# A change to a kernel

A Trainium2 kernel in raw Bass. Each change is traced through the code before it is run; then its result is given, and at the end why.

## The inputs

From the reference program:

~~~python
kernel_name = 'mk_seq_preln_d2_jaxref_r8_2b5cf1'
~~~

The reference program's inputs, by name, type and shape:

~~~text
L0_attn_x: float32 [1, 2048, 128]
L0_attn_wq: float32 [128, 1024]
L0_attn_wk: float32 [128, 1024]
L0_attn_wv: float32 [128, 1024]
L0_attn_wo: float32 [1024, 128]
L0_attn_ws1: float32 [128, 32]
L0_attn_bs1: float32 [32]
L0_attn_ws2: float32 [32, 1]
L0_attn_bs2: float32 [1]
L0_ffn_q_proj_w: float32 [128, 128]
L0_ffn_router_w: float32 [48, 128]
L0_ffn_aux_keys: float32 [512, 128]
L0_ffn_aux_values: float32 [512, 128]
L0_ffn_reliability_mask: float32 [512]
L0_ffn_unc_w1: float32 [32, 128]
L0_ffn_unc_b1: float32 [32]
L0_ffn_unc_w2: float32 [1, 32]
L0_ffn_unc_b2: float32 [1]
L0_ffn_gate_w1: float32 []
L0_ffn_gate_bias: float32 []
L1_attn_Wq: float32 [128, 128]
L1_attn_bq: float32 [128]
L1_attn_Wk: float32 [128, 128]
L1_attn_bk: float32 [128]
L1_attn_Wv: float32 [128, 128]
L1_attn_bv: float32 [128]
L1_attn_Wo: float32 [128, 128]
L1_attn_bo: float32 [128]
L1_ffn_alpha: float32 []
L1_ffn_w_gate: float32 [128, 8]
L1_ffn_b_gate: float32 [8]
L1_ffn_W1m: float32 [128, 512]
L1_ffn_b1m: float32 [512]
L1_ffn_W2m: float32 [512, 128]
L1_ffn_b2m: float32 [128]
L1_ffn_W1e: float32 [8, 128, 512]
L1_ffn_b1e: float32 [8, 512]
L1_ffn_W2e: float32 [8, 512, 128]
L1_ffn_b2e: float32 [8, 128]
~~~

## The kernel

This version passes the check below. Parts that the changes do not touch are left out, as marked.

~~~python
from contextlib import ExitStack
import numpy as np
import concourse.bass as bass
from concourse import mybir
F32 = mybir.dt.float32
BF16 = mybir.dt.bfloat16
F32R = mybir.dt.float32r
U32 = mybir.dt.uint32
ACT = mybir.ActivationFunctionType
ALU = mybir.AluOpType
AX_X = mybir.AxisListType.X
P = 128
N = 2048
D = 128
NT = N // P
BANK = 512
NC = N // BANK
TPB = BANK // P
# ... lines 19 to 25 left out
H1, HD1 = 16, 8
PARTS = 2
QROWS = PARTS * PARTS * HD1
KROWS = QROWS + PARTS
HALFP = P // 2
# ... lines 31 to 36 left out
def ln_block(nc, m, tag, first=False):
    with ExitStack() as ctx:
# ... lines 39 to 50 left out
        def _(sp):
# ... lines 52 to 54 left out
        def _(dve):
# ... lines 56 to 60 left out
            def variances(half, steps):
                own = slice(half * HALF, (half + 1) * HALF)
# ... lines 63 to 67 left out
            def invert(half):
                own = slice(half * HALF, (half + 1) * HALF)
# ... lines 70 to 86 left out
        def _(pool):
# ... lines 88 to 92 left out
        def _(act):
            for half in range(2):
                own = slice(half * HALF, (half + 1) * HALF)
                act.wait_ge(variance_steps, (2 * HALF + 1, 4 * HALF + 2)[half])
                nc.scalar.activation(m.std[:, own], m.rstd[:, own], ACT.Sqrt).then_inc(std_ready, 1)
            for c in range(NC):
                act.wait_ge(turned, c + 1)
                nc.scalar.activation(m.xnT[:, c * BANK:(c + 1) * BANK], m.psum[:, c, :], ACT.Copy)
        @block.tensor
        def _(pe):
            def keep_clock():
                nc.tensor.matmul(m.psum[:, NC, 0:P], m.ident[:, :], m.ones[:, :], start=True, stop=True)
            for step in range(2, 3 * HALF, 2):
                pe.wait_ge(variance_steps, step)
                keep_clock()
            for _ in range(FILLERS):
                keep_clock()
            for c in range(NC):
                pe.wait_ge(xn_ready, (TPB - 1) * (c + 1))
                pe.wait_ge(xn_pool_ready, c + 1)
                for i in range(TPB):
                    t = TPB * c + i
                    mm = nc.tensor.transpose(m.psum[:, c, i * P:(i + 1) * P], m.xn[:, t * D:(t + 1) * D], m.ident[:, :])
                mm.then_inc(turned, 1)
def setup_block(nc, m, a):
    with ExitStack() as ctx:
# ... lines 119 to 122 left out
        def _(sp):
            for half in range(2):
                own = slice(half * NT // 2, (half + 1) * NT // 2)
# ... lines 126 to 134 left out
        def _(dve):
# ... lines 136 to 140 left out
        def _(pool):
            nc.gpsimd.memset(m.ident[:, :], 0.0).then_inc(zeroed, 1)
# ... lines 143 to 152 left out
            nc.gpsimd.affine_select(out=m.ident[:, :], in_=m.ident[:, :], compare_op=ALU.not_equal, fill=1.0,
# ... lines 154 to 156 left out
            for part in range(2):
                for g0 in (0, P // 2):
                    rows = slice(g0, g0 + P // 2)
                    pool.wait_ge(patterned, 2 + 2 * (2 * part + g0 // (P // 2)))
                    i, w = m.split_ident[rows, part, :], m.split_mask[rows, part, :]
                    nc.gpsimd.affine_select(out=i, in_=i, compare_op=ALU.not_equal, fill=1.0,
                                            base=part * P // 2, pattern=[[-1, P]], channel_multiplier=1).then_inc(patterned, 1)
                    nc.gpsimd.affine_select(out=w, in_=w, compare_op=ALU.is_ge, fill=MASKED,
                                            base=part * P // 2, pattern=[[-1, P]], channel_multiplier=1).then_inc(patterned, 1)
def attn0_block(nc, m, a, loads):
    SCALE = HD0 ** -0.5
    TW = 3 * P
    with ExitStack() as ctx:
        def sb(name, shape, dt=F32):
            return ctx.enter_context(nc.sbuf_tensor(name, shape, dt))
        def sem(name):
            return ctx.enter_context(nc.semaphore(name))
# ... lines 174 to 196 left out
        low_ready = sem("low_ready")
# ... lines 198 to 200 left out
        v_ready, v_saved = sem("v_ready"), sem("v_saved")
# ... lines 202 to 223 left out
        def _(sp):
# ... lines 225 to 234 left out
            for r in range(0, LAST):
                for b in range(2):
                    sp.wait_ge(v_ready, r * 2 * NC + (b + 1) * NC)
# ... lines 238 to 243 left out
        def _(pe):
            nc.tensor.matmul(m.psum[0:UH, HIDDEN_B, 0:1], m.ws1[:, :], m.xnT[:, 0:1], start=True, stop=True).then_inc(score_hidden, 1)
# ... lines 246 to 249 left out
            def project(b, c, what, bank):
                if what == "v":
                    for i in range(TPB):
                        t = TPB * c + i
                        mm = nc.tensor.matmul(m.psum[:, bank, i * P:(i + 1) * P], m.xnT[:, t * P:(t + 1) * P],
                                              w_cur[:, b, 2, :], start=True, stop=True)
                    mm.then_inc(v_ready, 1)
                elif what == "q":
                    nc.tensor.matmul(m.psum[:, bank, :], w_cur[:, b, 0, :], m.xnT[:, c * BANK:(c + 1) * BANK],
                                     start=True, stop=True).then_inc(q_ready, 1)
                else:
                    nc.tensor.matmul(m.psum[:, bank, :], w_cur[:, b, 1, :], m.xnT[:, c * BANK:(c + 1) * BANK],
                                     start=True, stop=True).then_inc(k_ready, 1)
            def step(r, i, more=True):
                if i < ROUND or more:
# ... lines 265 to 271 left out
                    half = [slice(j * HD0, (j + 1) * HD0) for j in range(2)]
# ... lines 273 to 276 left out
                    for part in range(2):
                        for j in range(2):
                            mm = nc.tensor.matmul(m.psum[:, bank + j, 0:P], m.split_ident[half[j], part, :],
                                                  m.split_mask[half[j], part, :], start=False, stop=(part == 1))
                    mm.then_inc(scores_ready, 1)
                if job(i, more) and job(i, more)[1:] == (0, "q"):
                    q = job(i, more)[0]
                    pe.wait_ge(w_loaded[q % 2], (r + q // 2) * 48 + 48)
                    pe.wait_ge(v_saved, r * 2 * NC + q * NC)
                    project_globals(q % 2, J_B)
                w = i - 2
                if 0 <= w < ROUND or (w >= ROUND and more):
# ... lines 289 to 291 left out
                    for j in range(3):
                        mm = nc.tensor.transpose(m.psum[:, T_B, j * P:(j + 1) * P], pr[:, w % 4, j * P:(j + 1) * P],
                                                 m.ident[:, :])
                    mm.then_inc(pt_ready, 1)
                w = i - 3
                if 0 <= w < ROUND or (w >= ROUND and more):
                    b, s = w // NT % 2, w % NT
                    if s == 0:
                        pe.wait_ge(v_saved, r * 2 * NC + (w // NT + 1) * NC)
# ... lines 301 to 319 left out
                if job(i, more):
# ... lines 321 to 323 left out
                    elif what == "q":
                        pe.wait_ge(v_saved, r * 2 * NC + q * NC + c)
# ... lines 326 to 331 left out
            for c in range(NC):
# ... lines 333 to 338 left out
                if c >= 1:
                    pe.wait_ge(v_saved, c)
# ... lines 341 to 356 left out
        def _(dve):
            dve.sem_inc(y_added, 1)
            nc.vector.tensor_scalar(ws2r[:, :], m.ones[0:UH, :], m.ws2[:, 0:1], None, ALU.mult).then_inc(ws2_spread, 1)
            nc.vector.tensor_copy(gtok[:, 0:G0], m.xnT[:, 0:G0]).then_inc(token_copied, 1)
            nc.vector.tensor_copy(gtok[:, G0:2 * G0], m.xnT[:, 0:G0]).then_inc(token_copied, 1)
            def choose_token():
# ... lines 363 to 365 left out
                nc.vector.tensor_scalar(gate_m[:, :], gate_s[:, :], F32_LOW, None, ALU.is_lt).then_inc(low_ready, 1)
                dve.wait_ge(low_ready, 1)
                dve.wait_ge(token_copied, 2)
                for j in range(2):
                    nc.vector.copy_predicated(gtok[:, j * G0:j * G0 + 1], gate_m[:, :], m.xnT[:, G0:G0 + 1])\
# ... lines 371 to 384 left out
            def save_values(r, q, c, bank):
                dve.wait_ge(v_ready, r * 2 * NC + q * NC + c + 1)
                src = m.psum[:, bank, :].rearrange("p (t k) -> p t k", t=TPB)
                for j in range(2):
                    h = slice(j * HD0, (j + 1) * HD0)
                    mm = nc.vector.tensor_copy(vz[:, q % 2, j, TPB * c:TPB * (c + 1), h], src[:, :, h])
                mm.then_inc(v_saved, 1)
            def step(r, i, more=True):
# ... lines 393 to 418 left out
                if i % TPB == TPB - 1 and i > LAG:
# ... lines 420 to 422 left out
                    xg = m.x[:, g % NC * BANK:(g % NC + 1) * BANK]
# ... lines 424 to 439 left out
        def _(act):
            act.wait_ge(score_hidden, 1)
            nc.scalar.activation(gate_h[:, :], m.psum[0:UH, HIDDEN_B, 0:1], ACT.Gelu, bias=m.bs1[:, 0:1]).then_inc(score_gelu, 1)
            def save_queries(r, q, c):
                act.wait_ge(q_ready, r * 2 * NC + q * NC + c + 1)
                nc.scalar.activation(qs[:, q % 2, c * BANK:(c + 1) * BANK], m.psum[:, J_B, :],
                                     ACT.Copy, scale=SCALE).then_inc(q_saved, 1)
            def step(r, i, more=True):
# ... lines 448 to 462 left out
                if 0 <= w < ROUND or (w >= ROUND and more):
                    act.wait_ge(o_ready, r * ROUND + w + 1)
                    nc.scalar.activation(oT[:, w % 4, :], m.psum[:, O_B, 0:P], ACT.Copy).then_inc(o_saved, 1)
# ... lines 466 to 475 left out
        def _(pool):
            for p in range(0, PAIRS):
                for w in range(NT):
                    pool.wait_ge(rtotal_ready, p * NT + w + 1)
                    for cols, r in ((slice(0, 2 * P), slice(0, 2)), (slice(2 * P, 2 * WL), slice(2, 4))):
                        prw = pr[:, w % 4, cols].rearrange("p (j c) -> p j c", j=2)
# ... lines 482 to 484 left out
def memory_block(nc, m, a):
    REPLACED = -3e38
    REL_ROW = P // 2
    with ExitStack() as ctx:
        def sb(name, shape, dt=F32):
            return ctx.enter_context(nc.sbuf_tensor(name, shape, dt))
        def sem(name):
            return ctx.enter_context(nc.semaphore(name))
# ... lines 493 to 496 left out
        h1T = sb("h1T", [P, BANK])
# ... lines 498 to 526 left out
        def _(pe):
            nc.tensor.transpose(m.psum[:, 5, 0:P], m.qpT[:, :], m.ident[:, :]).then_inc(product_ready, 1)
            for c in range(NC):
                mm = nc.tensor.matmul(m.psum[c * UH:(c + 1) * UH, 4, :], m.uw1T[:, :], m.xnT[:, c * BANK:(c + 1) * BANK],
# ... lines 531 to 536 left out
            for c in range(NC):
                nc.tensor.matmul(m.psum[0:RD, c, :], routed[:, :], m.xnT[:, c * BANK:(c + 1) * BANK],
# ... lines 539 to 541 left out
            for s in range(NT + 3):
# ... lines 543 to 560 left out
                if 0 <= t < NT:
# ... lines 562 to 564 left out
                    for i in range(NKEY // P):
                        mm = nc.tensor.transpose(m.psum[:, 2 + t % 2, i * P:(i + 1) * P], wt[:, t % 2, i * P:(i + 1) * P],
                                                 m.ident[:, :])
# ... lines 568 to 580 left out
        def _(sp):
# ... lines 582 to 584 left out
        def _(pool):
# ... lines 586 to 591 left out
            for i, g0 in enumerate((0, HALFP)):
                edge = slice(g0 + QROWS, g0 + HALFP)
# ... lines 594 to 603 left out
        def _(dve):
# ... lines 605 to 609 left out
            for c in range(NC):
                dve.wait_ge(rq_ready, c + 2)
                nc.vector.tensor_copy(rqT[0:RD, c * BANK:(c + 1) * BANK], m.psum[0:RD, c, :]).then_inc(rq_saved, 1)
# ... lines 613 to 650 left out
                if 0 <= t < NT:
                    if t == 0:
                        dve.wait_ge(gate_ready, 1)
                    dve.wait_ge(wsum_ready, t + 1)
                    nc.vector.tensor_scalar(coef[:, t:t + 1], coef[:, t:t + 1], gate[:, t:t + 1], None, ALU.mult).then_inc(coef_ready, 1)
                t = s - 4
                if 0 <= t < NT:
                    dve.wait_ge(coef_ready, t + 1)
                    dve.wait_ge(agg_ready, t + 1)
                    dve.wait_ge(x_added, 1)
                    xt = m.x[:, t * D:(t + 1) * D]
                    nc.vector.scalar_tensor_tensor(xt, m.psum[:, 6 + t % 2, 0:D], coef[:, t:t + 1], xt,
                                                   ALU.mult, ALU.add).then_inc(y_added, 1)
                if s == 1:
                    gates()
        @block.scalar
        def _(act):
            act.wait_ge(product_ready, 1)
            nc.scalar.activation(qp[:, :], m.psum[:, 5, 0:P], ACT.Copy).then_inc(product_saved, 1)
            act.wait_ge(product_ready, 2)
            nc.scalar.activation(routed[:, :], m.psum[:, 6, 0:RD], ACT.Copy).then_inc(product_saved, 1)
            act.wait_ge(h1_ready, 1)
            nc.scalar.activation(h1T[:, :], m.psum[:, 4, :], ACT.Gelu, bias=m.ub1[:, 0:1]).then_inc(h1_saved, 1)
            def save_scores(t):
                act.wait_ge(sc_ready, t + 1)
                if t >= 4:
                    act.wait_ge(replaced, t - 3)
                nc.scalar.activation(sc[:, t % 4, :], m.psum[:, t % 2, :], ACT.Copy).then_inc(sc_saved, 1)
            save_scores(0)
            save_scores(1)
            act.wait_ge(var_ready, NT)
            nc.scalar.activation(logvar[:, :], mv[:, :, 1], ACT.Ln, bias=m.ones[:, 0:1], accum_out=logvar_sum[:, :])\
                .then_inc(logvar_ready, 1)
            act.wait_ge(learned_ready, 1)
            nc.scalar.activation(learned[:, :].rearrange("p (c i) -> p c i", i=TPB),
                                 m.psum[:, 5, 0:NT].rearrange("p (i c) -> p c i", c=NC), ACT.Sigmoid, bias=m.ub2[:, 0:1]).then_inc(sigmoid_ready, 1)
            for s in range(NT + 1):
                if s < NT:
                    act.wait_ge(nbest_ready, s + 1)
                    if s >= 2:
                        act.wait_ge(wt_ready, s - 1)
                    nc.scalar.activation(ex[:, s % 2, :], sc[:, s % 4, :], ACT.Exp, bias=nbest[:, s:s + 1]).then_inc(ex_ready, 1)
                if s == 1:
                    act.wait_ge(gate_step, 5)
                    nc.scalar.activation(gate[:, :], gate[:, :], ACT.Sigmoid, scale=m.gw[:, 0:1], bias=m.gb[:, 0:1])\
                        .then_inc(gate_ready, 1)
                t = s - 1
                if 0 <= t < NT:
                    act.wait_ge(wT_ready, t + 1)
                    if t >= 2:
                        act.wait_ge(agg_ready, t - 1)
                    nc.scalar.activation(wT[:, t % 2, :], m.psum[:, 2 + t % 2, :], ACT.Copy).then_inc(wT_saved, 1)
                if s + 2 < NT:
                    save_scores(s + 2)
def load_first(m, sp, u):
    i, c = 1 - u // NC, u % NC
    cols = slice(c * BANK, (c + 1) * BANK)
    sp.wait_ge(m.stored[u % 2], 16 * (u // 2 + 1))
    for j in range(PARTS):
        part = slice(HALFP + j * PARTS * HD1, HALFP + (j + 1) * PARTS * HD1)
        if i:
            sp.dma_start(m.kf[part, 0, cols].bitcast(F32), m.k_parts[:, 0:HD1, cols]).then_inc(m.first_k, 16)
        else:
            q = m.q_parts[j, 0:HD1, cols].rearrange("(o d) n -> o d n", o=1).broadcast_to([PARTS, HD1, BANK])
            sp.dma_start(m.qf[part, 0, cols].bitcast(F32), q).then_inc(m.first_q[c], 16)
def project1_block(nc, m, a):
    with ExitStack() as ctx:
        def sb(name, shape, dt=F32):
            return ctx.enter_context(nc.sbuf_tensor(name, shape, dt))
        def sem(name):
            return ctx.enter_context(nc.semaphore(name))
        wsw = sb("wsw", [P, 2, P])
        direct = sb("direct", [P, 2, BANK])
        partner = sb("partner", [P, 2, BANK])
        rot = sb("rot", [P, 3, BANK])
        parts = m.parts
        swapped = sem("swapped")
        qk_ready, partner_ready = sem("qk_ready"), sem("partner_ready")
        rot_ready, high_ready, low_ready = sem("rot_ready"), sem("high_ready"), sem("part_low_ready")
        v_ready, v_saved = sem("v1_ready"), sem("v1_saved")
        block = ctx.enter_context(nc.Block())
        weights, biases, biases_sw = (m.wqT, m.wkT), (m.bq, m.bk), (m.bqs, m.bks)
        JOBS = 2 * NC
        @block.tensor
        def _(pe):
            pe.wait_ge(swapped, 4)
            for u in range(JOBS):
                i, c = 1 - u // NC, u % NC
                if u >= 3:
                    pe.wait_ge(partner_ready, u - 2)
                rhs = m.xnT[:, c * BANK:(c + 1) * BANK]
                nc.tensor.matmul(m.psum[:, 2 * (u % 3), :], weights[i][:, :], rhs, start=True, stop=True)
                nc.tensor.matmul(m.psum[:, 2 * (u % 3) + 1, :], wsw[:, i, :], rhs, start=True, stop=True).then_inc(qk_ready, 1)
            for c in range(NC):
                if c >= 2:
                    pe.wait_ge(v_saved, c - 1)
                for i in range(TPB):
                    t = c * TPB + i
                    mm = nc.tensor.matmul(m.psum[:, 6 + c % 2, i * P:(i + 1) * P], m.xnT[:, t * P:(t + 1) * P], m.wvT[:, :],
                                          start=True, stop=True)
                mm.then_inc(v_ready, 1)
        @block.vector
        def _(dve):
            for i in range(2):
                src = weights[i][:, :].rearrange("p (f two) -> p f two", two=2)
                dst = wsw[:, i, :].rearrange("p (f two) -> p f two", two=2)
                for k in range(2):
                    nc.vector.tensor_copy(dst[:, :, k], src[:, :, 1 - k]).then_inc(swapped, 1)
            for u in range(JOBS):
                i, c = 1 - u // NC, u % NC
                dve.wait_ge(qk_ready, u + 1)
                if u >= 2:
                    dve.wait_ge(rot_ready, u - 1)
                cols = slice(c * BANK, (c + 1) * BANK)
                nc.vector.scalar_tensor_tensor(direct[:, u % 2, :], m.psum[:, 2 * (u % 3), :], biases[i][:, 0:1],
                                               m.cos[:, cols], ALU.add, ALU.mult)
                nc.vector.scalar_tensor_tensor(partner[:, u % 2, :], m.psum[:, 2 * (u % 3) + 1, :], biases_sw[i][:, 0:1],
                                               m.sin[:, cols], ALU.add, ALU.mult).then_inc(partner_ready, 1)
                dve.wait_ge(partner_ready, u + 1)
                if u >= 3:
                    dve.wait_ge(low_ready, u - 2)
                nc.vector.tensor_tensor(rot[:, u % 3, :], direct[:, u % 2, :], partner[:, u % 2, :], ALU.add).then_inc(rot_ready, 1)
        @block.scalar
        def _(act):
            for u in range(JOBS):
                i, c = 1 - u // NC, u % NC
                act.wait_ge(rot_ready, u + 1)
                nc.scalar.activation(parts[:, i, 0, c * BANK:(c + 1) * BANK], rot[:, u % 3, :], ACT.Copy).then_inc(high_ready, 1)
            for c in range(NC):
                act.wait_ge(v_ready, c + 1)
                nc.scalar.activation(m.v1[:, c * TPB:(c + 1) * TPB, :].rearrange("p t d -> p (t d)"), m.psum[:, 6 + c % 2, :],
                                     ACT.Copy).then_inc(v_saved, 1)
        @block.gpsimd
        def _(pool):
            for u in range(JOBS):
                i, c = 1 - u // NC, u % NC
                pool.wait_ge(high_ready, u + 1)
                cols = slice(c * BANK, (c + 1) * BANK)
                nc.gpsimd.tensor_tensor(parts[:, i, 1, cols], rot[:, u % 3, :], parts[:, i, 0, cols].bitcast(F32),
                                        ALU.subtract).then_inc(low_ready, 1)
        @block.sync
        def _(sp):
            for u in range(JOBS):
                i, c = 1 - u // NC, u % NC
                cols = slice(c * BANK, (c + 1) * BANK)
                sp.wait_ge(low_ready, u + 1)
                sp.dma_start((m.q_parts, m.k_parts)[i].rearrange("s r n -> r s n")[:, :, cols],
                             parts[:, i, :, cols].bitcast(F32)).then_inc(m.stored[u % 2], 16)
                if u >= 1:
                    load_first(m, sp, u - 1)
def attn1_block(nc, m, a, loads):
    SCALE = HD1 ** -0.5
    with ExitStack() as ctx:
        def sb(name, shape, dt=F32):
            return ctx.enter_context(nc.sbuf_tensor(name, shape, dt))
        def sem(name):
            return ctx.enter_context(nc.semaphore(name))
        SLOTS = 2
        VB = 3
        qf, kf = m.qf, m.kf
        vx = sb("vx", [P, VB, NT, VCOLS])
        pb = sb("pb", [P, 3, NC, BANK])
        rowmax = sb("rowmax", [P, 2, NT, 2])
        nfull = sb("nfull", [P, NT])
        nparts = sb("nparts", [P, PARTS * NT], F32R)
        nT = sb("nT", [PARTS * NT, P], F32R)
        acc = sb("acc", [P, BANK])
        rlast = sb("rlast", [P, NT])
        rows_loaded = [sem(f"rows_loaded{b}") for b in range(SLOTS)]
        scores_loaded = [sem(f"scores_loaded{b}") for b in range(SLOTS)]
        vx_zeroed, vx_ready = sem("vx_zeroed"), sem("vx_ready")
        rows_ready, rows_reduced = sem("rows_ready"), sem("rows_reduced")
        nmax_ready, nhigh_ready, nparts_ready = sem("nmax_ready"), sem("nhigh_ready"), sem("nparts_ready")
        nT_ready, nT_saved, max_rows_loaded = sem("nT_ready"), sem("nT_saved"), sem("max_rows_loaded")
        st_ready, exp_ready, av_done = sem("st_ready"), sem("exp1_ready"), sem("av_done")
        acc_saved, att_moved = sem("acc_saved"), sem("att_moved")
        x_biased, inverted, divided = sem("x_biased"), sem("inverted"), sem("divided")
        o_ready, x_added = sem("o1_ready"), sem("o1_added")
        last_ready, rlast_ready, x_final = sem("last_ready"), sem("rlast_ready"), sem("x_final")
        stats_ready, moments_ready, var_ready = sem("stats3_ready"), sem("moments3_ready"), sem("var3_ready")
        std_ready, rstd_ready = sem("std3_ready"), sem("rstd3_ready")
        xn_ready, xn_pool_ready, turned = sem("xn3_ready"), sem("xn3_pool_ready"), sem("turned3")
        main_loaded = sem("main_loaded")
        block = ctx.enter_context(nc.Block())
        M_B, A_B = 0, 6
        MAXIMA = (0, 1, 2, 3)
        TURNING = (4, 5, 7)
        UNITS = NT * NC
        HALVES = 2 * NT
        HALF_B = BANK // 2
        LEAD = 12
        STEPS = H1 * NT
        LOAD = 16 * 2 * PARTS
        UNITS_OF_CHUNK = TPB * NC
# ... lines 845 to 850 stand in the diff
        mv = m.moments[:, :].rearrange("p (t c) -> p t c", c=2)
        halves = m.psum[:, :, :].rearrange("p b (i c) -> p (b i) c", i=2)
        FIRST_HALF = (0, 8, 12, 4)
        def last_out(t):
            return halves[:, FIRST_HALF[t // TPB] + t % TPB, :]
        SCORES, ROWS = slice(0, HALFP), slice(HALFP, P)
        def slot(h):
            return h % SLOTS
        bank_of, freed_by = {}, {}
        last_reader = {bank: None for bank in TURNING}
        def take(use, ring, reader, count):
            bank = ring[len(bank_of) % len(ring)]
            bank_of[use], freed_by[use] = bank, last_reader.get(bank, (rows_reduced, H1 * HALVES))
            last_reader[bank] = (reader, count)
        take(("max", 0), TURNING, nT_saved, 1)
        for s in range(STEPS):
            for c in range(NC):
                take((s, c), TURNING if s < STEPS - NT else TURNING + MAXIMA[0:2], exp_ready, s * NC + c + 1)
                if s % NT == NT - 2 and c == 1 and s // NT + 1 < H1:
                    take(("max", s // NT + 1), TURNING, nT_saved, s // NT + 2)
        @block.sync
        def _(sp):
            def load(h, half, loaded):
                b = slot(h)
                hd = slice(h * HD1, (h + 1) * HD1)
                for j in range(PARTS):
                    part = slice(half.start + j * PARTS * HD1, half.start + (j + 1) * PARTS * HD1)
                    q = m.q_parts[j, hd, :].rearrange("(o d) n -> o d n", o=1).broadcast_to([PARTS, HD1, N])
                    sp.dma_start(qf[part, b, :].bitcast(F32), q).then_inc(loaded[b], 16)
                    sp.dma_start(kf[part, b, :].bitcast(F32), m.k_parts[:, hd, :]).then_inc(loaded[b], 16)
            def load_rows(h):
                if h >= SLOTS:
                    sp.wait_ge(rows_reduced, (h - SLOTS + 1) * HALVES)
                load(h, ROWS, rows_loaded)
            def load_scores(h):
                if h >= SLOTS:
                    sp.wait_ge(av_done, (h - SLOTS + 1) * NT)
                load(h, SCORES, scores_loaded)
            def max_rows(h):
                b = slot(h)
                sp.wait_ge(nT_saved, h + 1)
                for j in range(PARTS):
                    sp.dma_start(qf[QROWS + j:QROWS + j + 1, b, :].bitcast(F32),
                                 nT[j * NT:(j + 1) * NT, :].bitcast(F32)).then_inc(max_rows_loaded, 16)
            def move_sums(h):
                sp.wait_ge(acc_saved, h + 1)
                for c in range(NC):
                    for dst, r in ((m.sumsT, c * VCOLS), (m.attT, c * VCOLS + HD1)):
                        sp.dma_start(dst[h * HD1:(h + 1) * HD1, c * BANK:(c + 1) * BANK], acc[r:r + HD1, :]).then_inc(att_moved, 16)
            sp.wait_ge(m.stored[0], 16 * NC)
            load_first(m, sp, 2 * NC - 1)
            load_rows(1)
            load_scores(0)
            max_rows(0)
            load_rows(2)
            load_scores(1)
            for h in range(H1 - 1):
                max_rows(h + 1)
                if h + 3 < H1:
                    load_rows(h + 3)
                if h + 2 < H1:
                    load_scores(h + 2)
                move_sums(h)
                if h == 0:
                    for dst, src in loads:
                        sp.dma_start(dst, src, allow_slow_non_contiguous=True).then_inc(main_loaded, 16)
            sp.wait_ge(att_moved, (H1 - 1) * MOVES)
            sp.wait_ge(main_loaded, 16 * len(loads))
        @block.tensor
        def _(pe):
            def rows(g, n):
                t, c, u = n // NC, n % NC, n // 2
                b = slot(g)
                if n == 0 and g == 0:
                    pe.wait_ge(m.first_k, 16 * PARTS * NC)
                if g == 0 and n % UNITS_OF_CHUNK == 0:
                    pe.wait_ge(m.first_q[n // UNITS_OF_CHUNK], 16 * PARTS)
                if n == 0 and g:
                    pe.wait_ge(rows_loaded[b], (g // SLOTS + b) * LOAD)
                if n % 2 == 0 and g * HALVES + u >= 2:
                    pe.wait_ge(rows_reduced, g * HALVES + u - 1)
                mm = nc.tensor.matmul(m.psum[:, M_B + (u % 2) * 2 + n % 2, :], qf[ROWS, b, t * P:(t + 1) * P],
                                      kf[ROWS, b, c * BANK:(c + 1) * BANK], start=True, stop=True)
                if n % 2:
                    mm.then_inc(rows_ready, 1)
            def free_bank(use):
                if freed_by[use]:
                    reader, count = freed_by[use]
                    pe.wait_ge(reader, count)
                return bank_of[use]
            def turn_max(g):
                bank = free_bank(("max", g))
                pe.wait_ge(nparts_ready, g + 1)
                nc.tensor.transpose(m.psum[0:PARTS * NT, bank, 0:P], nparts[:, :].bitcast(F32), m.ident[:, :]).then_inc(nT_ready, 1)
            def weigh(h, t, part):
                if part == 0:
                    pe.wait_ge(exp_ready, h * UNITS + (t + 1) * NC)
                    if t == 0:
# ... lines 949 to 960 stand in the diff
                b = slot(h)
                if t == 0:
                    pe.wait_ge(scores_loaded[b], (h // SLOTS + 1) * LOAD)
                    pe.wait_ge(max_rows_loaded, (h + 1) * 32)
                def scores(c):
                    bank = free_bank((s, c))
                    nc.tensor.matmul(m.psum[:, bank, :], kf[SCORES, b, t * P:(t + 1) * P],
                                     qf[SCORES, b, c * BANK:(c + 1) * BANK], start=True, stop=True).then_inc(st_ready, 1)
                for c in range(NC):
                    n = UNITS + LEAD + s * NC + c
                    if c != 1:
                        scores(c)
                    if n < H1 * UNITS:
                        rows(n // UNITS, n % UNITS)
                    if c == 1:
                        scores(c)
                        if s >= 2:
                            weigh((s - 2) // NT, (s - 2) % NT, 0)
                        if t == NT - 2 and h + 1 < H1:
                            turn_max(h + 1)
                    if c == NC - 1 and s >= 2:
                        weigh((s - 2) // NT, (s - 2) % NT, 1)
            def project_heads(c):
                if c == 0:
                    pe.wait_ge(rows_reduced, H1 * HALVES)
                pe.wait_ge(divided, c + 1)
                if c >= 2:
                    pe.wait_ge(x_added, c - 1)
                for i in range(TPB):
                    t = c * TPB + i
                    mm = nc.tensor.matmul(m.psum[:, OUT_B[c % 2], i * P:(i + 1) * P], m.attT[0:MOVED, t * P:(t + 1) * P],
                                          m.woT[0:MOVED, :], start=True, stop=True)
                mm.then_inc(o_ready, 1)
            def project_last(c):
                if c == 0:
                    pe.wait_ge(acc_saved, H1)
                if FIRST_HALF[c] // 2 in OUT_B:
                    pe.wait_ge(x_added, NC)
                rows_of = slice(c * VCOLS, (c + 1) * VCOLS)
                for i in range(TPB):
                    mm = nc.tensor.matmul(last_out(c * TPB + i)[:, 0:D + 1], acc[rows_of, i * P:(i + 1) * P],
                                          m.wo_last[rows_of, :], start=True, stop=True)
                mm.then_inc(last_ready, 1)
            def turn():
                pe.wait_ge(x_final, HALF)
                for step in range(2, 2 * HALF, 2):
                    pe.wait_ge(stats_ready, step)
                    nc.tensor.matmul(m.psum[:, 0, 0:P], m.ident[:, :], m.ones[:, :], start=True, stop=True)
                for _ in range(FILLERS):
                    nc.tensor.matmul(m.psum[:, 0, 0:P], m.ident[:, :], m.ones[:, :], start=True, stop=True)
                for c in range(NC):
                    pe.wait_ge(xn_ready, (TPB - 1) * (c + 1))
                    pe.wait_ge(xn_pool_ready, c + 1)
                    bank = FIRST_HALF[c] // 2
                    for i in range(TPB):
                        t = TPB * c + i
                        mm = nc.tensor.transpose(m.psum[:, bank, i * P:(i + 1) * P], m.xn[:, t * D:(t + 1) * D], m.ident[:, :])
# ... lines 1018 to 1031 stand in the diff
            weigh(H1 - 1, NT - 2, 1)
            project_heads(0)
            weigh(H1 - 1, NT - 1, 0)
            weigh(H1 - 1, NT - 1, 1)
            project_heads(1)
            project_heads(2)
            project_last(0)
            project_heads(3)
            for c in range(1, NC):
                project_last(c)
            turn()
        @block.vector
        def _(dve):
            def reduce_rows(v):
                g, u = v // HALVES, v % HALVES
                dve.wait_ge(rows_ready, v + 1)
                nc.vector.tensor_reduce(rowmax[:, g % 2, u // 2, u % 2:u % 2 + 1],
                                        m.psum[:, M_B + (u % 2) * 2:M_B + (u % 2) * 2 + 2, :].rearrange("p b c -> p (b c)"),
                                        AX_X, ALU.max).then_inc(rows_reduced, 1)
            def save_maxima(g):
                dve.wait_ge(rows_reduced, (g + 1) * HALVES)
                if g >= 1:
                    dve.wait_ge(nparts_ready, g)
                nc.vector.tensor_reduce(nfull[:, :], rowmax[:, g % 2, :, :], AX_X, ALU.max, negate=True).then_inc(nmax_ready, 1)
            for v in range(H1 * HALVES):
                reduce_rows(v)
                if v % HALVES == HALVES - 1:
                    save_maxima(v // HALVES)
            def divide(c):
                cols = slice(c * BANK, (c + 1) * BANK)
                nc.vector.reciprocal(m.sumsT[0:MOVED, cols], m.sumsT[0:MOVED, cols]).then_inc(inverted, 1)
                dve.wait_ge(inverted, c + 1)
                nc.vector.tensor_tensor(m.attT[0:MOVED, cols], m.attT[0:MOVED, cols], m.sumsT[0:MOVED, cols],
                                        ALU.mult).then_inc(divided, 1)
            def add(c):
                dve.wait_ge(o_ready, c + 1)
                xc = m.x[:, c * BANK:(c + 1) * BANK]
                nc.vector.tensor_tensor(xc, xc, m.psum[:, OUT_B[c % 2], :], ALU.add).then_inc(x_added, 1)
            def add_last_head(c):
                dve.wait_ge(last_ready, c + 1)
                dve.wait_ge(x_added, c + 1)
                own = slice(c * TPB, (c + 1) * TPB)
                nc.vector.reciprocal(rlast[:, own], halves[:, FIRST_HALF[c]:FIRST_HALF[c] + TPB, D]).then_inc(rlast_ready, 1)
                dve.wait_ge(rlast_ready, c + 1)
                for t in range(c * TPB, (c + 1) * TPB):
                    xt = m.x[:, t * D:(t + 1) * D]
                    nc.vector.scalar_tensor_tensor(xt, last_out(t)[:, 0:D], rlast[:, t:t + 1], xt, ALU.mult, ALU.add).then_inc(x_final, 1)
            def stats(half):
                dve.wait_ge(x_final, (half + 1) * HALF)
                for t in range(half * HALF, (half + 1) * HALF):
                    nc.vector.bn_stats(m.stats[:, t * 6:t * 6 + 6], m.x[:, t * D:(t + 1) * D]).then_inc(stats_ready, 1)
            def variances(half):
                own = slice(half * HALF, (half + 1) * HALF)
                dve.wait_ge(stats_ready, (half + 1) * HALF)
                for t in range(half * HALF, (half + 1) * HALF):
                    nc.vector.bn_aggr(m.moments[:, t * 2:t * 2 + 2], m.stats[:, t * 6:t * 6 + 6]).then_inc(moments_ready, 1)
                dve.wait_ge(moments_ready, (half + 1) * HALF)
                nc.vector.tensor_scalar(m.rstd[:, own], mv[:, own, 1], EPS, None, ALU.add).then_inc(var_ready, 1)
            def invert(half):
                own = slice(half * HALF, (half + 1) * HALF)
                dve.wait_ge(std_ready, half + 1)
                nc.vector.reciprocal(m.rstd[:, own], m.std[:, own]).then_inc(rstd_ready, 1)
            def normalise(half):
                dve.wait_ge(rstd_ready, half + 1)
                for t in range(half * HALF, (half + 1) * HALF):
                    if t % TPB != POOL_TILE:
                        nc.vector.tensor_scalar(m.xn[:, t * D:(t + 1) * D], m.x[:, t * D:(t + 1) * D],
                                                mv[:, t, 0:1], m.rstd[:, t:t + 1], ALU.subtract, ALU.mult).then_inc(xn_ready, 1)
            dve.wait_ge(att_moved, (H1 - 1) * MOVES)
            for c in range(NC):
                divide(c)
            dve.wait_ge(x_biased, 1)
            for c in range(NC - 1):
                add(c)
            add_last_head(0)
            add(NC - 1)
            add_last_head(1)
            stats(0)
            variances(0)
            add_last_head(2)
# ... lines 1112 to 1119 left out
        def _(act):
            def save_turned(g):
# ... lines 1122 to 1124 left out
                nc.scalar.activation(nT[:, :], m.psum[0:PARTS * NT, bank_of[("max", g)], 0:P], ACT.Copy).then_inc(nT_saved, 1)
            def save_sums(h):
# ... lines 1127 to 1129 left out
                nc.scalar.activation(acc[:, :], m.psum[:, A_B, :], ACT.Copy).then_inc(acc_saved, 1)
            save_turned(0)
            for s in range(STEPS):
                h, t = s // NT, s % NT
                for c in range(NC):
# ... lines 1135 to 1141 left out
                    if c == 1 and t == NT - 2 and h + 1 < H1:
                        save_turned(h + 1)
            save_sums(H1 - 1)
            for half in range(2):
                own = slice(half * HALF, (half + 1) * HALF)
                act.wait_ge(var_ready, half + 1)
                nc.scalar.activation(m.std[:, own], m.rstd[:, own], ACT.Sqrt).then_inc(std_ready, 1)
            for c in range(NC):
                act.wait_ge(turned, c + 1)
                nc.scalar.activation(m.xnT[:, c * BANK:(c + 1) * BANK], m.psum[:, FIRST_HALF[c] // 2, :], ACT.Copy,
                                     accum_out=m.xnT_sum[:, c:c + 1])
        @block.gpsimd
        def _(pool):
# ... lines 1155 to 1158 left out
            for h in range(H1):
# ... lines 1160 to 1162 left out
                nc.gpsimd.tensor_tensor(vx[:, h % VB, :, HD1:2 * HD1], m.v1[:, :, h * HD1:(h + 1) * HD1], bv, ALU.add).then_inc(vx_ready, 1)
                for g in (range(VB) if h == VB - 1 else (h,) if h >= VB else ()):
# ... lines 1165 to 1169 left out
                    nc.gpsimd.tensor_tensor(nparts[:, NT:PARTS * NT], nfull[:, :], nparts[:, 0:NT].bitcast(F32),
                                            ALU.subtract).then_inc(nparts_ready, 1)
                if h == H1 // 2:
# ... lines 1173 to 1182 left out
def experts_block(nc, m, a, out):
    K = NETS * HT
    with ExitStack() as ctx:
        def sb(name, shape, dt=F32):
            return ctx.enter_context(nc.sbuf_tensor(name, shape, dt))
        def sem(name):
            return ctx.enter_context(nc.semaphore(name))
# ... lines 1190 to 1192 left out
        hT = sb("hT", [P, 2, K, BANK])
# ... lines 1194 to 1215 left out
        HALF_B = BANK // 2
        @block.sync
        def _(sp):
# ... lines 1219 to 1236 left out
        def _(dve):
# ... lines 1238 to 1263 left out
            for c in range(2):
                dve.wait_ge(y_ready, c + 1)
                xc = m.x[:, c * BANK:(c + 1) * BANK]
# ... lines 1267 to 1272 left out
            for c in range(NC - 1):
                dve.wait_ge(y_ready, 2 + c + 1)
                xc = m.x[:, c * BANK:(c + 1) * BANK]
                nc.vector.tensor_tensor(xc, xc, m.psum[:, PARTS_Y[c], :], ALU.add).then_inc(y_added, 1)
            for half, bank in enumerate(LAST_Y):
                dve.wait_ge(y_ready, 2 + NC + half)
                cols = slice(half * HALF_B, (half + 1) * HALF_B)
                xh = m.x[:, (NC - 1) * BANK + half * HALF_B:(NC - 1) * BANK + (half + 1) * HALF_B]
                nc.vector.tensor_tensor(xh, xh, m.psum[:, bank, cols], ALU.add).then_inc(y_added, 1)
        @block.gpsimd
        def _(pool):
# ... lines 1284 to 1289 left out
        def _(act):
# ... lines 1291 to 1300 left out
        def _(pe):
# ... lines 1302 to 1304 left out
            def hidden(c, i):
                for k in range(HT):
# ... lines 1307 to 1309 left out
                    nc.tensor.matmul(m.psum[:, n % RING, :], w1[:, i, k * P:(k + 1) * P], m.xnT[:, c * BANK:(c + 1) * BANK],
# ... lines 1311 to 1348 left out
def build(nc, a, out):
    with ExitStack() as ctx:
        def sb(name, shape, dt=F32):
            return ctx.enter_context(nc.sbuf_tensor(name, shape, dt))
# ... lines 1353 to 1355 left out
        m.xnT = sb("xnT", [P, N])
# ... lines 1357 to 1360 left out
        m.ident = sb("ident", [P, P])
# ... lines 1362 to 1372 left out
        m.psum = ctx.enter_context(nc.psum_tensor("psum", [P, 8, BANK], F32))
# ... lines 1374 to 1392 left out
        cos_t = nc.inline_tensor(np.tile(np.cos(angle), (H1, 1)).astype(np.float32), "cos_table").ap()
        sin_t = nc.inline_tensor(np.tile(np.sin(angle) * sign, (H1, 1)).astype(np.float32), "sin_table").ap()
# ... lines 1395 to 1402 left out
        for c in range(NC):
            rows = slice(c * UH, (c + 1) * UH)
# ... lines 1405 to 1410 left out
        for c in range(NC):
            loads.append((m.wo_last[c * VCOLS + HD1:c * VCOLS + 2 * HD1, 0:D], a["L1_attn_Wo"][(H1 - 1) * HD1:H1 * HD1, :]))
        with ExitStack() as layer:
            def lb(name, shape, dt=F32):
                return layer.enter_context(nc.sbuf_tensor(name, shape, dt))
# ... lines 1416 to 1424 left out
        with ExitStack() as layer:
            def lb(name, shape, dt=F32):
                return layer.enter_context(nc.sbuf_tensor(name, shape, dt))
            m.qf, m.kf = lb("qf", [P, 2, N], F32R), lb("kf", [P, 2, N], F32R)
            m.fill = lb("fill", [P, BANK], F32R)
            m.parts = lb("parts", [P, 2, PARTS, N], F32R)
            m.stored = [layer.enter_context(nc.semaphore(f"parts_stored{i}")) for i in range(2)]
            m.first_k = layer.enter_context(nc.semaphore("first_k"))
            m.first_q = [layer.enter_context(nc.semaphore(f"first_q{c}")) for c in range(NC)]
            memory_block(nc, m, a)
            m.q_parts = nc.dram_tensor("q_parts", [PARTS, P, N], F32, kind="Internal").ap()
            m.k_parts = nc.dram_tensor("k_parts", [PARTS, P, N], F32, kind="Internal").ap()
            m.v1, m.attT, m.sumsT = lb("v1", [P, NT, D]), lb("attT", [P, N]), lb("sumsT", [P, N])
# ... lines 1438 to 1468 left out
~~~

## The check

Each version is built for the chip and then run in the instruction-level simulator with its race detector on. The run must end, and the outputs must be finite and agree with the reference within bounds. A version can fail by a data race, a semaphore race, a deadlock, NaN or inf, wrong values, a read of memory that it has not written, or a refusal by the build. The simulator fills memory that was never written with NaN and refuses most reads of bytes that still belong to an earlier tile.

## Change 1, to the kernel above

~~~diff
--- before.py
+++ after.py
@@ -845,6 +845,7 @@
         MOVES = 16 * 2 * NC
         MOVED = (H1 - 1) * HD1
         OUT_B = (2, 3)
+        WARM, FILL = 8, 2
         HALF = NT // 2
         POOL_TILE = TPB - 1
         FILLERS = 6
@@ -949,12 +950,15 @@
                         if h >= 1:
                             pe.wait_ge(acc_saved, h)
                         pe.wait_ge(vx_ready, h + 1)
-                cols = slice(part * HALF_B, (part + 1) * HALF_B)
+                whole = h == H1 - 1
+                if whole and part == 1:
+                    return
+                cols = slice(0, BANK) if whole else slice(part * HALF_B, (part + 1) * HALF_B)
                 for c in range(NC):
                     mm = nc.tensor.matmul(m.psum[c * VCOLS:(c + 1) * VCOLS, A_B, cols], vx[:, h % VB, t, :],
                                           pb[:, (h * NT + t) % 3, c, cols], start=(t == 0 and part == 0),
-                                          stop=(t == NT - 1 and part == 1))
-                if part == 1:
+                                          stop=(t == NT - 1 and (part == 1 or whole)))
+                if part == 1 or whole:
                     mm.then_inc(av_done, 1)
             def step(s):
                 h, t = s // NT, s % NT
@@ -1018,14 +1022,20 @@
                     mm.then_inc(turned, 1)
             def keep_clock():
                 nc.tensor.matmul(m.psum[:, A_B, :], m.fill[SCORES, 0:P], m.fill[SCORES, :], start=True, stop=True)
+            for c in range(NC):
+                pe.wait_ge(m.first_k, 16 * PARTS * (c + 1))
+                for _ in range(WARM):
+                    keep_clock()
             for n in range(UNITS):
                 rows(0, n)
-                keep_clock()
+                for _ in range(FILL):
+                    keep_clock()
             for n in range(LEAD):
                 if n == 8:
                     turn_max(0)
                 rows(1, n)
-                keep_clock()
+                for _ in range(FILL):
+                    keep_clock()
             for s in range(STEPS):
                 step(s)
             weigh(H1 - 1, NT - 2, 0)
~~~

### Trace

1. The hunks in order.
 - Hunk 1 adds the Python constants `WARM, FILL = 8, 2`; no memory is touched.
 - Hunk 2 changes `weigh`. For h == H1-1 the part-0 call multiplies all 512 columns of `pb` into bank A_B = 6 and the part-1 call returns. The `stop` flag and the `av_done` increment move with it.
 - Hunk 3a puts a loop before the first `rows`: four waits on `m.first_k` at 32, 64, 96 and 128, each followed by 8 `keep_clock` matmuls (`m.fill` into bank 6).
 - Hunk 3b issues two `keep_clock` matmuls after each `rows(0, n)` and each `rows(1, n)` of the lead, where there was one.

2. Hunk 1. `WARM` is read only in the new loop, `FILL` only in the two filler loops. `m.fill` is a different attribute from `FILL`, and `FILLERS = 6` stays. Names do not clash.

3. Hunk 2, accumulation. Does the last head still start and stop its group properly? With h = 15, t = 0, part 0: `whole` is true, `cols = slice(0, BANK)`, and `start=(t == 0 and part == 0)` is true for the four c. Each c writes partitions c*VCOLS to (c+1)*VCOLS of bank 6. The Trainium skill's PSUM page says that a first matmul clears the bits of the whole 2 KiB bank on the quadrants it writes. In the half-column form, part 1 at t = 0 found its bits clear and overwrote. In the whole form all 512 columns are written by the first matmul. For t = 1 to 15, start is false and every column is added. For t = 15, `stop` is true through `whole`. The sums are the same, and 512 fp32 columns fit one bank.

4. Hunk 2, waits. The part-0 branch holds `pe.wait_ge(exp_ready, h * UNITS + (t + 1) * NC)`, with UNITS = 64. For h = 15, t = 0 that is 964, which counts all four chunks of that tile, so the columns formerly read at part 1 are already written. The t == 0 waits `acc_saved >= 15` and `vx_ready >= 16` are also in part 0. Part 1 has no wait of its own, so its early return drops none.

5. Hunk 2, count of `av_done`. Heads 0 to 14 increment at part 1, once per tile. Head 15 increments at part 0, once per tile, on the last of its four matmuls. The total stays 256, and a matmul completes in program order on this engine by the Trainium skill's TensorE page, so the increment covers all four. The calls after the steps, `weigh(H1 - 1, NT - 2, 0)` and `weigh(H1 - 1, NT - 1, 0)`, each do the full work and their part-1 partners return. No slot of `pb` is released before its last read. This closes.

6. Hunk 3b. `keep_clock` writes bank 6 with start=True. The first `weigh` is reached at s = 2, after these fillers on the same queue, and its own first matmul has start=True at t = 0 and clears the bits. PE writes land in issue order, so the fill values do not survive in the accumulation. More fillers change only time.

7. Hunk 3a, operands. `m.fill[SCORES, 0:P]` and `m.fill[SCORES, :]` are 64 partitions of an F32R tile, as in the fillers that already exist. Who writes `m.fill` is in lines left out; `project1_block` is printed whole and does not write it. The earlier first reader followed only the `first_k` and `first_q` waits, and the new loop precedes the latter. Bank 6 was read in `project1_block` by ACT (`m.psum[:, 6 + c % 2, :]`). The `first_k` and `first_q` DMAs do not depend on that read, so the old filler in bank 6 could only be ordered after it at the block boundary, which stands before the new loop too.

8. Hunk 3a, progress. Can 128 be reached? `load_first` with u = 0 to 3 gives i = 1, c = u, and j = 0, 1: two DMAs of 16 each, so 32 per chunk and 128 in all. SP issues these in `project1_block` at its u = 1 to 4, depending only on `m.stored`. The waits are reachable, so there is no hang.

9. Hunk 3a, meaning of the intermediate waits. Can `pe.wait_ge(m.first_k, 32)` be met only by chunk 0? The increments are `sp.dma_start(m.kf[part, 0, cols]..., ...).then_inc(m.first_k, 16)`. SP's order is: store 1, then `load_first(0)` after `stored[0] >= 16`; store 2, then `load_first(1)` after `stored[1] >= 16`; store 3, then `load_first(2)` after `stored[0] >= 32`; store 4, then `load_first(3)` after `stored[1] >= 32`. Each wait concerns a store. None is on `first_k`, so nothing makes load 0 complete before load 1 is issued.

10. K loads of neighbouring chunks therefore may be in flight together on one semaphore. The Trainium skill's DMA page says that completion is not FIFO per issuing engine, and that with two DMAs in flight on one semaphore a partial threshold can be filled by the later one's engine completions. So 32 may be made of load 0's 32, or of part of load 0 and part of load 1; 64 and 96 likewise. Only 128, the total, has one meaning.

11. Could something between them restore an order? PE's wait cannot hold back the K loads, because SP issues them in the previous block without any word from PE. If the block boundary waited for DMAs to land, the question would vanish, but no printed line says so, and `rows(0, 0)` itself waits `m.first_k` at 128 in the next block, which is needed only if the loads may still be outstanding there.

12. Comparison with the other DMA counters. `first_q` is one semaphore per chunk, each waited at its total 32. `stored` alternates by parity: store 2 is issued after `load_first(0)` has waited `stored[0] >= 16`, so that threshold has a single set of increments. `max_rows_loaded` at (h+1)*32: `max_rows(h+1)` waits `nT_saved >= h+2`, which follows `turn_max(h+1)` on PE, issued after PE passed the threshold for h. `att_moved` is waited on SP and DVE at its total. The new waits at 32, 64 and 96 are unlike all of these.

13. Does harmless data excuse it? The fillers after the new waits read only `m.fill`; `kf` is first read in `rows(0, 0)` after 128. So there is no data race and no wrong value from it. The check counts a wait that different increments can meet as a failure in itself, whether or not data hangs on it.

14. Weighing. The rewritten `weigh` is sound in flags, columns and counts, and the extra fillers are harmless. The one fault is `pe.wait_ge(m.first_k, 16 * PARTS * (c + 1))` for c = 0, 1, 2, on a semaphore that eight unordered DMAs raise. The forecast is a semaphore race on `first_k` at the first of those waits. The residual doubt is whether the detector or the block boundary treats those loads as ordered.

Verdict before the run: it fails with a semaphore race (chance of passing: 14 in 100).

### Result

The version failed with a semaphore race.

~~~text
SemaphoreRace: PE (I-7768) waits for semaphore $151 first_k >= 32, which can be met by SP (I-7369) (incremented it to 16), SP (I-7370) (incremented it to 32) and also by SP (I-7384) (incremented it to 112), SP (I-7385) (incremented it to 128): on hardware the wait may pass after either.
~~~

## Trying a fix

Step 9 of the trace found this fault, and step 10 the missing order. Semaphore $151 `first_k` reaches 32 through chunk 0's pair I-7369 and I-7370, while I-7384 and I-7385, listed at 112 and 128, can also meet the wait. Each chunk needs its own semaphore, awaited at its total.

~~~diff
--- before.py
+++ after.py
@@ -710,5 +710,5 @@
         part = slice(HALFP + j * PARTS * HD1, HALFP + (j + 1) * PARTS * HD1)
         if i:
-            sp.dma_start(m.kf[part, 0, cols].bitcast(F32), m.k_parts[:, 0:HD1, cols]).then_inc(m.first_k, 16)
+            sp.dma_start(m.kf[part, 0, cols].bitcast(F32), m.k_parts[:, 0:HD1, cols]).then_inc(m.first_k[c], 16)
         else:
             q = m.q_parts[j, 0:HD1, cols].rearrange("(o d) n -> o d n", o=1).broadcast_to([PARTS, HD1, BANK])
@@ -924,5 +924,6 @@
                 b = slot(g)
                 if n == 0 and g == 0:
-                    pe.wait_ge(m.first_k, 16 * PARTS * NC)
+                    for k in range(NC):
+                        pe.wait_ge(m.first_k[k], 16 * PARTS)
                 if g == 0 and n % UNITS_OF_CHUNK == 0:
                     pe.wait_ge(m.first_q[n // UNITS_OF_CHUNK], 16 * PARTS)
@@ -1024,5 +1025,5 @@
                 nc.tensor.matmul(m.psum[:, A_B, :], m.fill[SCORES, 0:P], m.fill[SCORES, :], start=True, stop=True)
             for c in range(NC):
-                pe.wait_ge(m.first_k, 16 * PARTS * (c + 1))
+                pe.wait_ge(m.first_k[c], 16 * PARTS)
                 for _ in range(WARM):
                     keep_clock()
@@ -1440,5 +1441,5 @@
             m.parts = lb("parts", [P, 2, PARTS, N], F32R)
             m.stored = [layer.enter_context(nc.semaphore(f"parts_stored{i}")) for i in range(2)]
-            m.first_k = layer.enter_context(nc.semaphore("first_k"))
+            m.first_k = [layer.enter_context(nc.semaphore(f"first_k{c}")) for c in range(NC)]
             m.first_q = [layer.enter_context(nc.semaphore(f"first_q{c}")) for c in range(NC)]
             memory_block(nc, m, a)
~~~

Each `m.first_k[c]` receives exactly two increments of 16, so 32 is its total and admits one meaning. `rows(0, 0)` still waits for all four chunks before it reads `kf`, and the warm matmuls stay spread over the arrivals. The patch takes three more semaphores. The remaining risks are a use of `m.first_k` in a left-out line, the semaphore total, or a fault around `m.fill` that the first message hid; all look small. Chance of passing: 88 in 100.

The patched version stopped with an error in the simulator.

~~~text
RuntimeError: Attempt to wait on semaphore #104 y2_added but uncleared and last updated by zeroed
~~~

### A second try, on top of the first

The run names no race on `first_k`, so the first cause is not contradicted, but the patch fell short: it took three more semaphores. The new message says that `y2_added` has number #104, last updated under the name `zeroed` and never cleared. `zeroed` is the semaphore of `setup_block`. Likely the three extra names pushed a later allocation round onto that used number, since the kernel with one `first_k` passes. A repair therefore has to keep the old number of semaphores and still give 32, 64 and 96 one meaning. `load_first` can do that: before the K pair of chunk c, SP waits until `first_k` holds 32 for each earlier chunk. Every increment beyond a threshold that PE awaits is then ordered after the increments that the threshold counted.

~~~diff
--- before.py
+++ after.py
@@ -707,8 +707,10 @@
     cols = slice(c * BANK, (c + 1) * BANK)
     sp.wait_ge(m.stored[u % 2], 16 * (u // 2 + 1))
+    if i and c:
+        sp.wait_ge(m.first_k, 16 * PARTS * c)
     for j in range(PARTS):
         part = slice(HALFP + j * PARTS * HD1, HALFP + (j + 1) * PARTS * HD1)
         if i:
-            sp.dma_start(m.kf[part, 0, cols].bitcast(F32), m.k_parts[:, 0:HD1, cols]).then_inc(m.first_k[c], 16)
+            sp.dma_start(m.kf[part, 0, cols].bitcast(F32), m.k_parts[:, 0:HD1, cols]).then_inc(m.first_k, 16)
         else:
             q = m.q_parts[j, 0:HD1, cols].rearrange("(o d) n -> o d n", o=1).broadcast_to([PARTS, HD1, BANK])
@@ -924,6 +926,5 @@
                 b = slot(g)
                 if n == 0 and g == 0:
-                    for k in range(NC):
-                        pe.wait_ge(m.first_k[k], 16 * PARTS)
+                    pe.wait_ge(m.first_k, 16 * PARTS * NC)
                 if g == 0 and n % UNITS_OF_CHUNK == 0:
                     pe.wait_ge(m.first_q[n // UNITS_OF_CHUNK], 16 * PARTS)
@@ -1025,5 +1026,5 @@
                 nc.tensor.matmul(m.psum[:, A_B, :], m.fill[SCORES, 0:P], m.fill[SCORES, :], start=True, stop=True)
             for c in range(NC):
-                pe.wait_ge(m.first_k[c], 16 * PARTS)
+                pe.wait_ge(m.first_k, 16 * PARTS * (c + 1))
                 for _ in range(WARM):
                     keep_clock()
@@ -1441,5 +1442,5 @@
             m.parts = lb("parts", [P, 2, PARTS, N], F32R)
             m.stored = [layer.enter_context(nc.semaphore(f"parts_stored{i}")) for i in range(2)]
-            m.first_k = [layer.enter_context(nc.semaphore(f"first_k{c}")) for c in range(NC)]
+            m.first_k = layer.enter_context(nc.semaphore("first_k"))
             m.first_q = [layer.enter_context(nc.semaphore(f"first_q{c}")) for c in range(NC)]
             memory_block(nc, m, a)
~~~

The semaphore count is again that of the passing kernel, so `y2_added` should get its former number. SP awaits 32, 64 and 96, each already issued in full by its own earlier calls, so no cycle arises, and the later pair starts only after each wait. PE's thresholds then have one meaning each. What remains is a fault in the rewritten `weigh` or around `m.fill` that the earlier stops hid. Chance of passing: 90 in 100.

The patched version passed the check.

The run confirms that the check accepts three partial thresholds on one `first_k` once SP orders the chunks; it was not run on a chip. This cures the race and keeps the change whole, but gives up overlap between K loads of different chunks and holds SP's later DMAs behind those waits. "Each chunk needs its own semaphore" is false: one suffices with that order. The link from semaphore count to `y2_added` guessed at left-out lines; the pass fits it without proving it. That a repair "has to keep the old number of semaphores" is therefore not shown either.

## Why change 1 failed

The settled rule decides it: an increment that a wait does not count is safe when ordered after the wait, or after the increments that the wait counted. Among DMAs' increments it races when ordered after neither. The DMA page, cited in step 10, gives no such order between DMAs in flight. Before the change, `rows` waited on `first_k` at its total alone, which takes all eight DMAs.

The first patch met a second refusal. The simulator does not accept a wait on a semaphore number whose last update came under another name and was not cleared. Separate semaphores gave each threshold one meaning, but that version could not run to its end. The order that SP adds in `load_first` needs no new semaphore.

By the code, only the checker objects to the original partial waits. They gate nothing but fillers that read `m.fill`; `kf` is first read after 128, so early passing on a chip would shift filler timing only.

The trace in hindsight. Steps 9 and 10 decided it. Step 13 rightly found the data unharmed.

Step 8 is false in "depending only on `m.stored`": SP's queue also passes `sp.wait_ge(low_ready, u + 1)` before each of those calls. Its counts, 32 per chunk and 128 in all, hold, and so does its finding of no hang. Step 11 is false in "without any word from PE": `low_ready` follows, through Pool, ACT and DVE, from PE's `qk_ready` in `project1_block`. Its point holds, since the new wait on PE comes only in the later block and cannot hold the loads back. Step 9's "Each wait concerns a store" passes over the same `low_ready` wait, but "None is on `first_k`" holds.

Recounted and right: 964 in step 4, 256 in step 5, the four `stored` thresholds in step 9.

Step 7 rested on left-out lines for the writer of `m.fill`. The first result settles the doubt of steps 11 and 14: the detector does treat the loads as unordered, although the wait stands in a later block. The patched version keeps the new `weigh` and all the fillers and passes, so the check found no second fault in the change itself. The stop at `y2_added` belonged to the first patch.

To carry over. When a change adds waits at partial counts of a semaphore raised by several DMAs, check that each DMA beyond a threshold is ordered after that wait, or after the completion of the DMAs which the threshold counts. Where it is ordered after neither, the wait races, even when it merely paces filler matmuls; a wait at the total leaves no DMA uncounted. More semaphores may also shift the numbers of later ones, as the second refusal suggests, so check that no later wait falls on a number that an earlier semaphore left uncleared.
